# A change to a kernel

A Trainium2 kernel in raw Bass. Each change is traced through the code before it is run; then its result is given, and at the end why.

## The inputs

From the reference program:

~~~python
kernel_name = 'mk_flamingo_gated_d2_seqx_r8_3b1b01'
~~~

The reference program's inputs, by name, type and shape:

~~~text
x: float32 [16, 64, 512]
ctx_4096: float32 [16, 64, 512]
pos_BxS2: int32 [16, 64]
mask_BxSxS2_ik0: int32 [16, 64, 64]
mask_BxSxS2_ff0: float32 [16, 64, 64]
g_xattn: float32 [2]
g_ffn: float32 [2]
L0_xattn_Wq: float32 [512, 4096]
L0_xattn_Wk: float32 [512, 1024]
L0_xattn_Wv: float32 [512, 1024]
L0_xattn_Wo: float32 [4096, 512]
L0_ffn_A: float32 [8, 16, 512]
L0_ffn_B: float32 [8, 512, 16]
L0_ffn_Wr: float32 [8, 512]
L0_ffn_br: float32 [8]
L1_xattn_wq: float32 [512, 4096]
L1_xattn_wk: float32 [512, 1024]
L1_xattn_wv: float32 [512, 1024]
L1_xattn_wo: float32 [4096, 512]
L1_ffn_gate_t: int32 [1792, 512]
L1_ffn_up_t: int32 [1792, 512]
L1_ffn_down_t: int32 [512, 1792]
L1_ffn_gate_s: float32 [1792]
L1_ffn_up_s: float32 [1792]
L1_ffn_down_s: float32 [512]
~~~

## The kernel

This version passes the check below. Parts that the changes do not touch are left out, as marked.

~~~python
from contextlib import ExitStack
import concourse.bass as bass
from concourse import mybir
P = 128
F32 = mybir.dt.float32
F32R = mybir.dt.float32r
I32 = mybir.dt.int32
U8 = mybir.dt.uint8
ALU = mybir.AluOpType
ACT = mybir.ActivationFunctionType
AX_X = mybir.AxisListType.X
BATCH, SEQ, DM = 16, 64, 512
TOK = BATCH * SEQ
NT = TOK // P
KC = DM // P
HALF = TOK // 2
D = 128
NG, HPG = 8, 4
# ... lines 19 to 22 left out
FFT = FF // P
NFP = FFT // 2
RH, RR = 8, 16
# ... lines 26 to 29 left out
class Group:
    def __init__(self, added, register=None, least=1):
        self.added, self.register, self.least = added, register, least
    def __add__(self, n):
        return Group(self.added + n, self.register, self.least)
    def within(self, first, end):
        return self.register is not None or first <= self.added < end
    def number(self, per_group, c):
        c += self.added * per_group
        return c if self.register is None else self.register * per_group + c
    def count(self, per_group, c):
        assert self.register is None or (self.least + self.added) * per_group + c > 0
        return self.number(per_group, c)
# ... lines 43 to 48 left out
def ahead(g, t):
    return (g, t + 1) if t < NT - 1 else (g + 1, 0)
# ... lines 51 to 82 left out
class Norm:
    def __init__(self, nc, sems, m, name, x_res, xn_parts, ring, banks, ident):
        self.nc, self.x_res, self.xn_parts, self.ring, self.banks, self.ident = nc, x_res, xn_parts, ring, banks, ident
        self.stats, self.mv = m.sb(name + "stats", [P, 2, 6]), m.sb(name + "mv", [P, NT, 2])
        self.var_eps, self.minus_mean, self.power, self.rstd, self.shift = (
# ... lines 88 to 97 stand in the diff
    def pool_setup(self, pool):
        self.nc.gpsimd.memset(self.power[:], -0.5).then_inc(self.power_ready, 1)
        pool.wait_ge(self.power_ready, 1)
# ... lines 101 to 105 left out
    def scalar_apply(self, act, t):
        act.wait_ge(self.rstd_ready, 2 * t + 2)
        if t >= 2:
            act.wait_ge(self.tr_done, t - 1)
        self.nc.scalar.activation(self.ring[:, t % 2, :], self.x_res[:, t, :], ACT.Identity, bias=self.shift[:, t:t + 1],
                                  scale=self.rstd[:, t:t + 1]).then_inc(self.xn_ready, 1)
    def tensor_transpose(self, pe, t):
# ... lines 113 to 118 left out
        last.then_inc(self.tr_done, 1)
    def scalar_high(self, act, t):
        act.wait_ge(self.tr_done, t + 1)
        self.nc.scalar.activation(self.xn_parts[0][:, :, t * P:(t + 1) * P], by_chunk(self.banks[t % len(self.banks)][:]),
                                  ACT.Copy).then_inc(self.hi, 1)
    def vector_low(self, dve, t):
        dve.wait_ge(self.hi, t + 1)
        self.nc.vector.tensor_tensor(self.xn_parts[1][:, :, t * P:(t + 1) * P], by_chunk(self.banks[t % len(self.banks)][:]),
                                     self.xn_parts[0][:, :, t * P:(t + 1) * P].bitcast(F32), ALU.subtract).then_inc(self.lo, 1)
class Weights:
    def __init__(self, nc, m, sem, arrays):
        self.nc, self.arrays = nc, arrays
        self.wq_raw, self.wq = m.sb("wq_raw", [P, 2, KC, D]), m.parts("wq", [P, HPG, KC, D])
        self.wk_raw, self.wk = m.sb("wk_raw", [P, KC, D]), m.parts("wk", [P, KC, D])
        self.wv_raw, self.wv = m.sb("wv_raw", [P, KC, D]), m.parts("wv", [P, KC, D])
        self.wo_raw, self.wo = m.sb("wo_raw", [P, HPG, DM]), m.parts("wo", [P, HPG, DM])
# ... lines 135 to 138 left out
    def source(self, which, g, layer):
        if g.register is None:
            layer = g.added // NG
        return self.arrays[layer][which], g + -NG * layer
    def load_wq(self, sp, g, h, layer):
        w, i = self.source(0, g, layer)
        wait_count(sp, self.wq_lo, g, HPG, h - 1)
        sp.dma_start(self.wq_raw[:, h % 2], w.rearrange("(c p) n -> p c n", p=P)[:, :, bass.ds(i.number(HPG * D, h * D), D)])\
          .then_inc(self.wq_loaded[h % 2], 16)
    def load_wk(self, sp, g, layer):
        w, i = self.source(1, g, layer)
        wait_count(sp, self.wk_lo, g, 1, 0)
        sp.dma_start(self.wk_raw[:], w.rearrange("(c p) n -> p c n", p=P)[:, :, bass.ds(i.number(D, 0), D)]).then_inc(self.wk_loaded, 16)
    def load_wv(self, sp, g, layer):
        w, i = self.source(2, g, layer)
        wait_count(sp, self.wv_lo, g, 1, 0)
        sp.dma_start(self.wv_raw[:], w.rearrange("(c p) n -> p c n", p=P)[:, :, bass.ds(i.number(D, 0), D)]).then_inc(self.wv_loaded, 16)
    def load_wo(self, sp, g, layer):
        w, i = self.source(3, g, layer)
        wait_count(sp, self.wo_lo_pool, g, 2, 0)
        wait_count(sp, self.wo_lo_dve, g, 2, 0)
        sp.dma_start(self.wo_raw[:], w[bass.ds(i.number(HPG * D, 0), HPG * D), :].rearrange("(h p) n -> p h n", p=P)).then_inc(self.wo_loaded, 16)
    def high_wq(self, act, g, h):
        wait_count(act, self.wq_loaded[h % 2], g, 32, 16 * (h // 2) + 16)
        self.nc.scalar.activation(self.wq[0][:, h], self.wq_raw[:, h % 2], ACT.Copy).then_inc(self.wq_hi, 1)
    def high_wk(self, act, g):
        wait_count(act, self.wk_loaded, g, 16, 16)
        self.nc.scalar.activation(self.wk[0][:], self.wk_raw[:], ACT.Copy).then_inc(self.wk_hi, 1)
    def high_wv(self, act, g):
        wait_count(act, self.wv_loaded, g, 16, 16)
        self.nc.scalar.activation(self.wv[0][:], self.wv_raw[:], ACT.Copy).then_inc(self.wv_hi, 1)
    def high_wo(self, act, g):
        wait_count(act, self.wo_loaded, g, 16, 16)
        for h in (0, 2, 1, 3):
            self.nc.scalar.activation(self.wo[0][:, h], self.wo_raw[:, h], ACT.Copy).then_inc(self.wo_hi, 1)
    def low_wq(self, pool, g, h):
        wait_count(pool, self.wq_hi, g, HPG, h + 1)
        self.nc.gpsimd.tensor_tensor(self.wq[1][:, h], self.wq_raw[:, h % 2], self.wq[0][:, h].bitcast(F32), ALU.subtract).then_inc(self.wq_lo, 1)
    def low_wk(self, pool, g):
        wait_count(pool, self.wk_hi, g, 1, 1)
        self.nc.gpsimd.tensor_tensor(self.wk[1][:], self.wk_raw[:], self.wk[0][:].bitcast(F32), ALU.subtract).then_inc(self.wk_lo, 1)
    def low_wv(self, pool, g):
        wait_count(pool, self.wv_hi, g, 1, 1)
        self.nc.gpsimd.tensor_tensor(self.wv[1][:], self.wv_raw[:], self.wv[0][:].bitcast(F32), ALU.subtract).then_inc(self.wv_lo, 1)
    def low_wo_pool(self, pool, g):
        for i, h in enumerate((0, 1)):
            wait_count(pool, self.wo_hi, g, HPG, 2 * i + 1)
            self.nc.gpsimd.tensor_tensor(self.wo[1][:, h], self.wo_raw[:, h], self.wo[0][:, h].bitcast(F32), ALU.subtract).then_inc(self.wo_lo_pool, 1)
    def low_wo_vector(self, dve, g):
        for i, h in enumerate((2, 3)):
            wait_count(dve, self.wo_hi, g, HPG, 2 * i + 2)
            self.nc.vector.tensor_tensor(self.wo[1][:, h], self.wo_raw[:, h], self.wo[0][:, h].bitcast(F32), ALU.subtract).then_inc(self.wo_lo_dve, 1)
def load_phase(nc, sems, w, ctx_in, x_in, pos_in, tab_in, tab1_in, gx_in, gf_in, mask_in, x_res, ctx_parts, xn_parts, tables, rope1,
               x_mask, hidden, shown, gates, ident):
    with ExitStack() as c:
# ... lines 194 to 207 left out
        norm = Norm(nc, sems, m, "n0_", x_res, xn_parts, ring, [m.bank(f"ld_nt{i}") for i in range(3)], ident)
# ... lines 209 to 216 left out
        first = Group(0)
        block = c.enter_context(nc.Block())
        @block.sync
        def _(sp):
            sp.dma_start(pos_i[:], pos_in).then_inc(pos_loaded, 16)
            for t in range(NT):
                sp.dma_start(x_res[:, t, :], x_in[t * P:(t + 1) * P, :]).then_inc(x_loaded[t], 16)
                if t >= 2:
                    if t >= CTX_SLOTS:
                        sp.wait_ge(ctx_tr, t - CTX_SLOTS + 1)
                    sp.dma_start(ctx_nat[:, t % CTX_SLOTS, :], ctx_in[t * P:(t + 1) * P, :]).then_inc(ctx_loaded[t], 16)
# ... lines 228 to 241 stand in the diff
        def _(act):
            def table_out(n):
                act.wait_ge(tab_mm, n + 1)
# ... lines 245 to 249 left out
            norm.scalar_apply(act, 0)
            for t in range(NT + 2):
# ... lines 252 to 254 left out
                if t + 1 < NT:
                    norm.scalar_apply(act, t + 1)
                if t >= 2:
                    norm.scalar_high(act, t - 2)
# ... lines 259 to 275 stand in the diff
        def _(pool):
            nc.gpsimd.memset(ident[:], 0.0).then_inc(ident_zero, 1)
            pool.wait_ge(ident_zero, 1)
# ... lines 279 to 281 left out
            norm.pool_setup(pool)
            for t in range(NT):
                norm.pool_rstd(pool, t)
                if t == 5:
# ... lines 286 to 295 stand in the diff
                dve.wait_ge(ctx_hi, t + 1)
                nc.vector.tensor_tensor(ctx_parts[1][:, :, t * P:(t + 1) * P], by_chunk(tr[t % 3][:]),
                                        ctx_parts[0][:, :, t * P:(t + 1) * P].bitcast(F32), ALU.subtract).then_inc(ctx_lo, 1)
# ... lines 299 to 305 left out
            norm.vector_stats(dve, 0)
            dve.wait_ge(pos_step, 3)
            nc.vector.tensor_tensor(posf[:], posf[:], wrap, ALU.add).then_inc(pos_step, 1)
# ... lines 309 to 311 left out
            norm.vector_stats(dve, 1)
            dve.wait_ge(pos_step, 5)
            for q in range(MAX_POS // P):
                nc.vector.tensor_scalar(onehot[:, q, :], wrap, rowid[:, q:q + 1], None, ALU.is_equal).then_inc(onehot_ready, 1)
            for t in range(NT + 2):
                if t < NT:
# ... lines 318 to 325 stand in the diff
            nc.vector.tensor_scalar(shown[:], x_mask[:].bitcast(I32), 0, None, ALU.not_equal).then_inc(mask_done, 1)
        @block.tensor
        def _(pe):
            def rotary_table(pe, n):
                table, h = n // 2, n % 2
# ... lines 331 to 333 left out
                if table:
                    pe.wait_ge(tab_out, h + 1)
                steps = [(q, part) for q in range(MAX_POS // P) for part in tab_parts]
                for i, (q, part) in enumerate(steps):
                    last = nc.tensor.matmul(tb[h][:], part[:, q, table, :], onehot[:, q, h * HALF:(h + 1) * HALF],
# ... lines 339 to 341 left out
            for t in range(NT + 2):
# ... lines 343 to 349 left out
                if t >= 2:
                    norm.tensor_transpose(pe, t - 2)
                if t >= NT - 2:
                    rotary_table(pe, t - NT + 2)
class AttentionSignals:
    def __init__(self, sem):
# ... lines 356 to 361 left out
        self.probT_hi, self.probT_lo, self.oT_hi, self.oT_lo, self.acc_done = (
            sem(n) for n in ("probT_hi", "probT_lo", "oT_hi", "oT_lo", "acc_done"))
class TernaryRange:
# ... lines 365 to 371 stand in the diff
        self.nc, self.first_group, self.places, self.largest = nc, first_group, places, largest
        self.views = (down_in.rearrange("(c p) f -> p c f", p=P), gate_in.rearrange("(f p) d -> p f d", p=P), up_in.rearrange("(f p) d -> p f d", p=P))
# ... lines 374 to 377 left out
    def load(self, sp, g, t):
# ... lines 379 to 381 left out
        pair = n + 1 if n.register is not None else Group((n.added + 1) % NFP)
        for which in self.LOADS[t]:
            if which == self.GATE:
                wait_count(sp, self.looked, n, self.PER_GROUP, self.ORDER.index((self.DOWN, 1)) + 1)
# ... lines 386 to 388 left out
            if which == self.DOWN:
                place, src = self.places[0].rearrange("p (c f) -> p c f", c=KC), view[:, :, bass.ds(pair.number(2 * P, 0), 2 * P)]
            else:
                place, src = self.places[which - self.GATE].rearrange("p (f d) -> p f d", f=2), view[:, bass.ds(pair.number(2, 0), 2), :]
            sp.dma_start(place, src).then_inc(self.loaded[which], 16)
    def look(self, dve, g, t):
        if t < 2:
            g = g + -1
        if t not in self.LOOKS or not self.due(g):
            return
        n = g + -self.first_group
        for which, half in self.LOOKS[t]:
            c = self.ORDER.index((which, half))
            wait_count(dve, self.loaded[which], n, 16, 16)
            src = self.places[which == self.UP][:, half * HALF:(half + 1) * HALF]
# ... lines 404 to 410 left out
def attention_phase(nc, sems, layer, w, sig, masks, cos, sin, gate, x_res, xn_parts, ctx_parts, prefetch, int_range, ident):
    first_group, end_group = layer * NG, (layer + 1) * NG
    with ExitStack() as c:
        m = Chip(nc, c)
        name = f"a{layer}_"
        qT = m.sb(name + "qT", [P, BATCH, HPG, SEQ])
# ... lines 417 to 424 left out
        oT = m.parts(name + "oT", [P, 2, HPG, 2, SEQ])
# ... lines 426 to 429 left out
        norm = Norm(nc, sems, m, f"n{layer + 1}_" if layer == 0 else "n3_", x_res, xn_parts, rot, proj_bank, ident)
        def in_layer(g):
            return g.within(first_group, end_group)
        def weights_due(g):
            return g.within(first_group + 1, min(end_group, LAYERS * NG - 1) + 1)
        def norm_step(g, t):
            return -1 if g.register is not None else (g.added - end_group + 1) * NT + t
        def by_pool(g, t):
            return g.register is None and g.added == end_group - 1 and 1 <= t < NT - 1
# ... lines 439 to 442 left out
        def unit_at(g, t, which):
            if len(PROJ[t]) > which and in_layer(proj_group(g, t)):
# ... lines 445 to 449 left out
        def run_steps(eng, step):
# ... lines 451 to 453 left out
            body(Group(first_group - 1))
            body(Group(first_group))
            with eng.Fori(first_group + 1, end_group - 2) as g:
                body(Group(0, g, first_group + 1))
            body(Group(end_group - 2))
            body(Group(end_group - 1))
            step(Group(end_group), 2)
            step(Group(end_group), 3)
        @block.sync
        def _(sp):
            def step(g, t):
                if t == 2:
                    for h in range(2):
                        if weights_due(g + 2):
                            w.load_wq(sp, g + 2, h, layer)
                elif t == 3 and weights_due(g + 2):
                    w.load_wv(sp, g + 2, layer)
                elif t == 4 and weights_due(g + 2):
                    w.load_wk(sp, g + 2, layer)
                elif t == 0 and weights_due(g + 1):
                    w.load_wq(sp, g + 1, 2, layer)
                elif t == 1 and weights_due(g + 1):
                    w.load_wq(sp, g + 1, 3, layer)
# ... lines 477 to 482 stand in the diff
            prefetch(sp)
        @block.tensor
        def _(pe):
            def project(g, t, which):
                if (found := unit_at(g, t, which)) is None:
# ... lines 488 to 490 left out
                j = UNITS.index(unit)
# ... lines 492 to 494 left out
                elif before[0] == "x":
                    wait_count(pe, sig.v_lo, gb, 2, before[2] + 1)
                else:
                    wait_count(pe, sig.cos_done, gb, NR, ROPES.index(before) + 1)
# ... lines 499 to 503 left out
                else:
                    if kind == "q":
                        wait_count(pe, w.wq_lo, g, HPG, h + 1)
                        weights, moving = [part[:, h] for part in w.wq], xn_parts
                    elif kind == "k":
# ... lines 509 to 518 left out
            def scores(g, t):
                if not in_layer(g):
# ... lines 521 to 523 left out
                for pair in range(HPG // 2):
# ... lines 525 to 530 left out
            def transpose_probs(g, t):
                if not in_layer(g):
# ... lines 533 to 535 left out
                for pair in range(HPG // 2):
                    last = nc.tensor.transpose(t_bank[:, pair * P:(pair + 1) * P], prob[:, t % 2, pair * P:(pair + 1) * P], ident[:])
                last.then_inc(sig.t_done, 1)
            def probs_values(g, t):
                if not in_layer(g):
# ... lines 541 to 549 left out
            def output(g, t):
                if not in_layer(g):
# ... lines 552 to 557 left out
                else:
                    wait_count(pe, sig.acc_done, g, NT, t)
                for h in range(HPG):
                    for n, (a, b) in enumerate(PASSES):
                        last = nc.tensor.matmul(o_bank[:], oT[a][:, t % 2, h].rearrange("p b s -> p (b s)"), w.wo[b][:, h, :],
                                                start=(h == 0 and n == 0), stop=(h == HPG - 1 and n == 2))
                last.then_inc(sig.o_done, 1)
            def step(g, t):
                scores(*ahead(g, t))
# ... lines 567 to 572 left out
                if n == 3:
                    pe.wait_ge(sig.v_lo, 2 * end_group)
                    pe.wait_ge(sig.cos_done, NR * end_group)
                if 3 <= n < NT + 3:
                    norm.tensor_transpose(pe, n - 3)
            run_steps(pe, step)
        @block.scalar
        def _(act):
            def rotate_or_copy(g, t, which):
                if (found := unit_at(g, t, which)) is None:
# ... lines 583 to 585 left out
                bank = proj_bank[UNITS.index(unit) % 2]
                wait_count(act, sig.proj_done, g, NU, UNITS.index(unit) + 1)
                if kind == "v":
                    nc.scalar.activation(vT[:], bank[:], ACT.Copy).then_inc(sig.vT_ready, 1)
                elif kind == "x":
# ... lines 591 to 593 left out
                else:
                    r = ROPES.index(unit)
# ... lines 596 to 598 left out
            def exponentials(g, t):
                if not in_layer(g):
# ... lines 601 to 603 left out
            def probs_high(g, t):
                if not in_layer(g):
# ... lines 606 to 608 left out
            def heads_high(g, t):
                if not in_layer(g):
# ... lines 611 to 614 left out
            def scale_output(g, t):
                if by_pool(g, t):
                    if t == 1:
                        act.wait_ge(sig.rope_done, NR * end_group)
                        act.wait_ge(sig.v_lo, 2 * end_group)
                    act.wait_ge(sig.o_done, g.added * NT + t + 1)
                    if t >= 3:
                        act.wait_ge(sig.acc_done, g.added * NT + t - 1)
                    nc.scalar.activation(scaled[t % 2][:], o_bank[:], ACT.Copy, scale=gate).then_inc(o_scaled, 1)
            def split_wq(g, h):
                if weights_due(g):
                    wait_count(act, sig.proj_done, g + -1, NU, UNITS.index(("q", h, 1)) + 1)
                    w.high_wq(act, g, h)
            def split_k_or_v(g, kind):
                if weights_due(g):
                    wait_count(act, sig.proj_done, g + -1, NU, UNITS.index((kind, 0, 1)) + 1)
                    (w.high_wk if kind == "k" else w.high_wv)(act, g)
            def split_wo(g):
                if weights_due(g):
                    wait_count(act, sig.o_done, g, NT, 0)
                    w.high_wo(act, g)
            def step(g, t):
# ... lines 637 to 640 left out
                if 4 <= n < NT + 4:
                    norm.scalar_high(act, n - 4)
                probs_high(g, t)
                if 3 <= n < NT + 3:
                    norm.scalar_apply(act, n - 3)
                exponentials(*ahead(g, t))
# ... lines 647 to 649 left out
                if t == 2:
                    split_k_or_v(g + 1, "v")
                if t == 3:
# ... lines 653 to 661 stand in the diff
            def times_sin(g, t, which):
                if (found := unit_at(g, t, which)) is None or found[1][0] not in "qk":
                    return
                g, unit = found
                r = ROPES.index(unit)
                wait_count(pool, sig.rot_ready, g, 2 * NR, 2 * r + 2)
                nc.gpsimd.tensor_tensor(by_batch(rot[:, r % 2, :]), by_batch(rot[:, r % 2, :]), sin(unit[2]), ALU.mult).then_inc(sig.sin_done, 1)
            def step(g, t):
# ... lines 670 to 672 left out
                if t in SPLIT_Q and weights_due(g + SPLIT_Q[t][0]):
                    w.low_wq(pool, g + SPLIT_Q[t][0], SPLIT_Q[t][1])
                if t == 2 and weights_due(g + 1):
                    w.low_wv(pool, g + 1)
                if t == 3 and weights_due(g + 1):
# ... lines 678 to 692 stand in the diff
            def rotary_or_low(g, t, which):
                if (found := unit_at(g, t, which)) is None:
                    return
                g, unit = found
                kind, _, half = unit
                bank = proj_bank[UNITS.index(unit) % 2]
# ... lines 699 to 705 left out
                r = ROPES.index(unit)
                wait_count(dve, sig.rot_ready, g, 2 * NR, 2 * r + 2)
                wait_count(dve, sig.rope_done, g, NR, r)
                nc.vector.tensor_tensor(by_batch(qcos[:]), by_batch(bank[:]), cos(half), ALU.mult).then_inc(sig.cos_done, 1)
                wait_count(dve, sig.cos_done, g, NR, r + 1)
# ... lines 711 to 717 stand in the diff
                both_pairs = [P, 2, 2 * SEQ]
                pairs = sc[:].rearrange("p (a n) -> p a n", a=2)
                bank = s_bank[:, 0:256].rearrange("p (a n) -> p a n", a=2)
                def for_tile(mask):
                    return mask[:, b, :].rearrange("p b k -> p (b k)").unsqueeze(1).to_broadcast(both_pairs)
                wait_count(dve, sig.exp_ready, g, NT, t)
                wait_count(dve, sig.s_done, g, NT, t + 1)
                if len(masks) == 2:
                    nc.vector.scalar_tensor_tensor(out=pairs, in0=bank, scalar=SCALE, in1=for_tile(masks[0]),
                                                   op0=ALU.mult, op1=ALU.mult).then_inc(sig.s_read, 1)
                    wait_count(dve, sig.s_read, g, NT, t + 1)
                    nc.vector.scalar_tensor_tensor(out=pairs, in0=for_tile(masks[1]), scalar=-1e9, in1=pairs,
                                                   op0=ALU.mult, op1=ALU.add).then_inc(sig.s_masked, 1)
                    wait_count(dve, sig.s_masked, g, NT, t + 1)
                else:
                    nc.vector.scalar_tensor_tensor(out=pairs, in0=bank, scalar=SCALE, in1=for_tile(masks[0]),
                                                   op0=ALU.mult, op1=ALU.add).then_inc(sig.s_read, 1)
                    wait_count(dve, sig.s_read, g, NT, t + 1)
                rows = [P, 4, SEQ]
                sc4 = by_batch(sc[:])
                pr4 = by_batch(prob[:, t % 2, :])
# ... lines 739 to 750 stand in the diff
                wait_count(dve, sig.probT_hi, g, NT, t + 1)
                nc.vector.tensor_tensor(probT[1][:, t % 2, :], t_bank[:, 0:256], probT[0][:, t % 2, :].bitcast(F32), ALU.subtract)\
                  .then_inc(sig.probT_lo, 1)
            def heads_low(g, t):
                if not in_layer(g):
# ... lines 756 to 760 left out
            def accumulate(g, t):
                if not in_layer(g) or by_pool(g, t):
                    return
                wait_count(dve, sig.o_done, g, NT, t + 1)
                nc.vector.scalar_tensor_tensor(out=x_res[:, t, :], in0=o_bank[:], scalar=gate, in1=x_res[:, t, :],
                                               op0=ALU.mult, op1=ALU.add).then_inc(sig.acc_done, 1)
            def step(g, t):
                n = norm_step(g, t)
                gb, tb = back(g, t)
# ... lines 770 to 791 stand in the diff
    HT = NT // 2
    with ExitStack() as c:
# ... lines 794 to 796 left out
        low = m.sb("lr_low", [P, NT, RD + RH])
# ... lines 798 to 807 left out
        norm = Norm(nc, sems, m, "n2_", x_res, xn_parts, ring, tr, ident)
        wt_tr, wt_hi, wt_lo, bT_ready, low_mm, low_out, chain, exp_done, lowS_ready, lt_tr, lt_out, o_done, acc_done, gate_ready, mask_loaded = (
            sems("lr_" + n) for n in ("wt_tr", "wt_hi", "wt_lo", "bT", "low_mm", "low_out", "chain", "exp", "lowS", "lt_tr", "lt_out", "o_done",
                                      "acc", "gate", "mask"))
# ... lines 812 to 825 left out
        def _(pe):
# ... lines 827 to 844 left out
            for t in range(NT + 3):
# ... lines 846 to 850 left out
                if 1 <= t <= NT:
# ... lines 852 to 855 left out
                    if u >= 2:
                        pe.wait_ge(acc_done, u - 1)
                    nc.tensor.matmul(o_bank[u % 2][:], lowT[:, u % 2, :], bT[:], start=True, stop=True).then_inc(o_done, 1)
                if t >= 3:
                    norm.tensor_transpose(pe, t - 3)
        @block.scalar
        def _(act):
# ... lines 863 to 867 left out
            for t in range(NT):
                act.wait_ge(low_mm, t + 1)
                nc.scalar.activation(low[:, t, :], lo_bank[t % 2][:, 0:RD + RH], ACT.Copy).then_inc(low_out, 1)
# ... lines 871 to 873 left out
            for t in range(NT + 3):
                if 2 <= t < NT + 2:
                    norm.scalar_apply(act, t - 2)
# ... lines 877 to 881 left out
                if t >= 3:
                    norm.scalar_high(act, t - 3)
        @block.gpsimd
        def _(pool):
            norm.pool_setup(pool)
            for t in range(NT):
                norm.pool_rstd(pool, t)
        @block.vector
        def _(dve):
# ... lines 891 to 894 left out
            for half in range(2):
# ... lines 896 to 898 left out
                nc.vector.tensor_tensor(logit[:, tiles], low[:, tiles, RD:RD + RH], br.unsqueeze(1).to_broadcast(block_shape), ALU.add)\
# ... lines 900 to 913 left out
                nc.vector.tensor_tensor(lowS[:, tiles].rearrange("p t (h r) -> p t h r", r=RR),
                                        low[:, tiles, 0:RD].rearrange("p t (h r) -> p t h r", r=RR),
                                        score[:, tiles].unsqueeze(3).to_broadcast([P, HT, RH, RR]), ALU.mult).then_inc(lowS_ready, 1)
            dve.wait_ge(gate_ready, 1)
            for t in range(NT + 2):
                if t < NT:
                    dve.wait_ge(o_done, t + 1)
                    nc.vector.scalar_tensor_tensor(out=x_res[:, t, :], in0=o_bank[t % 2][:], scalar=gate[:, 0:1], in1=x_res[:, t, :],
                                                   op0=ALU.mult, op1=ALU.add).then_inc(acc_done, 1)
                if t < NT:
                    dve.wait_ge(acc_done, t + 1)
                    norm.vector_stats(dve, t)
                if t >= 2:
                    norm.vector_low(dve, t - 2)
# ... lines 928 to 930 left out
def ternary_phase(nc, sems, gate_in, up_in, down_in, down_s_in, first_pair, scales_nat, largest, prefetched, x_res,
                  xn_parts, gates, out, ident):
    with ExitStack() as c:
# ... lines 934 to 940 left out
        silu = m.sb("silu", [P, 2, HALF])
        hid = m.sb("hid", [P, 2, HALF])
        acc = m.sb("acc", [P, NT, DM])
        scales = m.sb("ff_scales", [P, 2, FFT])
# ... lines 945 to 949 left out
        u_bank = [m.bank(f"ff_u{i}") for i in range(2)]
        d_bank = [m.bank(f"ff_d{i}") for i in range(2)]
# ... lines 952 to 965 stand in the diff
        class Pair(Group):
            def valid(self):
                return self.register is not None or 0 <= self.added < NFP
        def run_pairs(eng, iteration):
            iteration(Pair(0))
            with eng.Fori(1, NFP - 1) as i:
                iteration(Pair(0, i))
            iteration(Pair(NFP - 1))
        def nxt(i, n=1):
            return Pair(i.added + n, i.register, i.least)
        @block.sync
        def _(sp):
            def load(i):
                if not i.valid():
                    return
                wait_count(sp, cast, i, 3, 0)
                for n, view in enumerate((gate_v, up_v)):
                    if i.register is not None or i.added > 0:
# ... lines 984 to 987 left out
            sp.dma_start(down_s[:], down_s_in.unsqueeze(0).to_broadcast([P, DM])).then_inc(down_s_loaded, 16)
            load(Pair(1))
# ... lines 990 to 996 stand in the diff
        def _(pe):
            def transpose(i, n, plan=WIDE):
# ... lines 999 to 1001 left out
                wait_count(pe, cast, i, 3, w + 1)
# ... lines 1003 to 1009 left out
                last.then_inc(tr_done, 1)
            def products(i, n, plan):
                f, half = UNITS_FF[n]
                wait_count(pe, plan.split, i, len(TR), 2 * f + 2)
                wait_count(pe, hid_ready, i, 4, n - 1)
# ... lines 1015 to 1020 left out
                last.then_inc(prod_done, 1)
            def down(i, first_tile, plan):
# ... lines 1023 to 1025 left out
                wait_count(pe, h_lo, i, 4, 2 * (first_tile // (NT // 2)) + 2)
                for t in range(first_tile, first_tile + 2):
                    wait_count(pe, acc_done, i, NT, t - 1)
# ... lines 1029 to 1032 left out
                    last.then_inc(d_done, 1)
            def iteration(i, plan):
# ... lines 1035 to 1043 left out
                if i.register is None and i.added == NFP - 1:
# ... lines 1045 to 1053 left out
            def feed_forward(plan):
                run_pairs(pe, lambda i: iteration(i, plan))
                down(Pair(NFP - 1), 4, plan)
                down(Pair(NFP - 1), 6, plan)
            pe.wait_ge(widest_done, 1)
            nc.tensor.transpose(d_bank[1][0:1, 0:P], widest[:], ident[:]).then_inc(widest_tr, 1)
# ... lines 1060 to 1065 left out
            pe.wait_ge(widest_done, 3)
# ... lines 1067 to 1072 left out
        def _(act):
            def high_part(i, n):
                if not i.valid():
                    return
                w, f = TR[n]
                wait_count(act, tr_done, i, len(TR), n + 1)
                nc.scalar.activation(w_parts[w][0][:, f, :], tr[n % 2][:], ACT.Copy).then_inc(w_hi, 1)
            def silu_of(i, n):
                f = UNITS_FF[n][0]
                wait_count(act, pair_scale_ready, i, 1, 1)
                wait_count(act, prod_done, i, 4, n + 1)
                nc.scalar.activation(silu[:, n % 2, :], g_bank[n % 2][:], ACT.Silu, scale=pair_scale[:, f:f + 1]).then_inc(silu_ready, 1)
            def hidden_high(i, n):
                f, half = UNITS_FF[n]
                wait_count(act, hid_ready, i, 4, n + 1)
                wait_count(act, d_done, i, NT, NT // 2 * (half + 1) - NT)
                nc.scalar.activation(hid_parts[0][:, f, half * HALF:(half + 1) * HALF], hid[:, n % 2, :], ACT.Copy).then_inc(h_hi, 1)
# ... lines 1090 to 1098 stand in the diff
                hidden_high(i, 1)
                silu_of(i, 2)
                hidden_high(i, 2)
                if not (i.register is None and i.added == NFP - 1):
                    high_part(nxt(i), 0)
                    high_part(nxt(i), 1)
                silu_of(i, 3)
                hidden_high(i, 3)
            act.wait_ge(scales_tr, 1)
            nc.scalar.activation(scales[:], d_bank[0][:, 0:2 * FFT].rearrange("p (n f) -> p n f", n=2), ACT.Copy).then_inc(scales_ready, 1)
# ... lines 1109 to 1114 stand in the diff
            nc.gpsimd.memset(acc[:], 0.0).then_inc(acc_zero, 1)
            pool.wait_ge(down_s_ready, 1)
            for t in range(NT):
                pool.wait_ge(acc_done, NT * (NFP - 2) + t + 1)
# ... lines 1119 to 1124 stand in the diff
                wait_count(dve, loaded[n], i, 16, 16 if n == 2 else 0)
                wait_count(dve, tr_done, i, len(TR), (-2, -2, 0)[n])
                first = n < 2 and i.register is None and i.added == 0
                nc.vector.tensor_copy(nat[:, n], first_pair[n] if first else nat_i[:, n]).then_inc(cast, 1)
            def low_of_weights(i, n):
# ... lines 1130 to 1132 left out
                wait_count(dve, w_hi, i, len(TR), n + 1)
                nc.vector.tensor_tensor(w_parts[w][1][:, f, :], tr[n % 2][:], w_parts[w][0][:, f, :].bitcast(F32), ALU.subtract).then_inc(w_lo, 1)
# ... lines 1135 to 1137 left out
            def hidden_product(i, n):
                f, half = UNITS_FF[n]
                wait_count(dve, silu_ready, i, 4, n + 1)
                wait_count(dve, h_lo, i, 4, n - 1)
                scale = scales[:, 1, bass.ds(i.number(2, f), 1)]
                nc.vector.scalar_tensor_tensor(out=hid[:, n % 2, :], in0=u_bank[n % 2][:], scalar=scale, in1=silu[:, n % 2, :],
                                               op0=ALU.mult, op1=ALU.mult).then_inc(hid_ready, 1)
            def hidden_low(i, n):
                f, half = UNITS_FF[n]
                cols = slice(half * HALF, (half + 1) * HALF)
                wait_count(dve, h_hi, i, 4, n + 1)
                nc.vector.tensor_tensor(hid_parts[1][:, f, cols], hid[:, n % 2, :], hid_parts[0][:, f, cols].bitcast(F32),
                                        ALU.subtract).then_inc(h_lo, 1)
            def accumulate(i, t):
                if not i.valid():
                    return
                wait_count(dve, d_done, i, NT, t + 1)
                if not (i.register is None and i.added == NFP - 1):
                    nc.vector.tensor_tensor(acc[:, t, :], d_bank[t % 2][:], acc[:, t, :], ALU.add).then_inc(acc_done, 1)
                    return
# ... lines 1158 to 1164 stand in the diff
                    if plan is WIDE:
                        low_of_weights(i, n)
                hidden_product(i, 0)
# ... lines 1168 to 1195 left out
            nc.vector.reduce_max(widest[:], largest[:, 0, :], AX_X).then_inc(widest_done, 1)
# ... lines 1197 to 1199 left out
            dve.wait_ge(widest_tr, 1)
            nc.vector.reduce_max(row_max[:], d_bank[1][0:1, 0:P], AX_X).then_inc(widest_done, 1)
            dve.wait_ge(widest_done, 2)
            nc.vector.tensor_scalar(wide[:], row_max[:], EXACT_IN_HIGH_PART, None, ALU.is_gt).then_inc(widest_done, 1)
            def feed_forward(plan):
                if plan is WIDE:
# ... lines 1206 to 1208 left out
                for t in range(4, NT):
                    accumulate(Pair(NFP - 1), t)
            cast_to_float(Pair(0), 2)
            dve.wait_ge(down_s_loaded, 16)
            nc.vector.tensor_scalar(down_sg[:], down_s[:], gates[:, 3:4], None, ALU.mult).then_inc(down_s_ready, 1)
            dve.wait_ge(scales_ready, 1)
            dve.wait_ge(acc_zero, 1)
            dve.wait_ge(down_s_ready, 1)
            dve.wait_ge(widest_done, 3)
# ... lines 1218 to 1222 left out
def flamingo(nc, a, out):
    with ExitStack() as c:
# ... lines 1225 to 1236 left out
        x_res = m.sb("x_res", [P, NT, DM])
# ... lines 1238 to 1264 left out
        with ExitStack() as during_attention:
# ... lines 1266 to 1270 left out
            load_phase(nc, sems, w, a["ctx_4096"].rearrange("b s d -> (b s) d"), a["x"].rearrange("b s d -> (b s) d"),
                       a["pos_BxS2"].rearrange("b s -> (b s)").unsqueeze(0).to_broadcast([P, TOK]), a["tables"], a["table1"],
                       a["g_xattn"].unsqueeze(0).to_broadcast([P, 2]), a["g_ffn"].unsqueeze(0).to_broadcast([P, 2]),
                       a["mask_BxSxS2_ik0"], x_res, ctx_parts, xn_parts, tables, rope1, x_mask, hidden, shown, gates, ident)
            phase_ends()
            attention_phase(nc, sems, 0, w, sig, (shown, hidden), half_of(0), half_of(1), gates[:, 0:1], x_res, xn_parts, ctx_parts,
                            prefetch_low_rank, None, ident)
            phase_ends()
            low_rank_phase(nc, sems, a_nat, wr_nat, b_nat, br, prefetched, a["mask_BxSxS2_ff0"], x_mask, x_res, xn_parts, gates, ident)
            phase_ends()
            int_range = TernaryRange(nc, lasting_sem, NG, integers, largest, gate_in, up_in, down_in)
            attention_phase(nc, sems, 1, w, sig, (x_mask,), every_batch(0), every_batch(1), gates[:, 1:2], x_res, xn_parts, ctx_parts,
# ... lines 1283 to 1313 left out
~~~

## The check

Each version is built for the chip and then run in the instruction-level simulator with its race detector on. The run must end, and the outputs must be finite and agree with the reference within bounds. A version can fail by a data race, a semaphore race, a deadlock, NaN or inf, wrong values, a read of memory that it has not written, or a refusal by the build. The simulator fills memory that was never written with NaN and refuses most reads of bytes that still belong to an earlier tile. The race detector takes semaphore waits and drains, with what follows from them, as order. Queue order serves between TensorE's matmuls and transposes, except in the row-tile case below; on another engine it does not order a compute instruction's write after an earlier compute instruction's read, whatever the distance. It also counts as data races, when nothing orders them, two engines on one PSUM bank and 32-partition quadrant, reads included; two matmuls from different row tiles of one tiling mode into one bank and quadrant; and two Pool instructions in which different Q7 cores both read or both write the same 16 partitions, the cores being counted from each operand's start partition. A wait on an engine's compute instruction covers its earlier compute instructions. Most reads of SBUF or PSUM bytes last written under another tensor's name are refused, padding included.

## Change 1, to the kernel above

~~~diff
--- before.py
+++ after.py
@@ -88,10 +88,16 @@
             m.sb(name + n, [P, NT]) for n in ("var_eps", "minus_mean", "power", "rstd", "shift"))
         self.stats_done, self.aggr_done, self.eps_done, self.power_ready, self.rstd_ready, self.xn_ready, self.tr_done, self.hi, self.lo = (
             sems(name + n) for n in ("stats", "aggr", "eps", "power", "rstd", "xn", "tr", "hi", "lo"))
-    def vector_stats(self, dve, t):
+    def vector_stats(self, dve, t, low=None):
         self.nc.vector.bn_stats(self.stats[:, t % 2, :], self.x_res[:, t, :]).then_inc(self.stats_done, 1)
+        if low is not None and low >= 0:
+            self.vector_low(dve, low)
+        self.vector_aggregate(dve, t)
+        self.vector_variance(dve, t)
+    def vector_aggregate(self, dve, t):
         dve.wait_ge(self.stats_done, t + 1)
         self.nc.vector.bn_aggr(self.mv[:, t, :], self.stats[:, t % 2, :]).then_inc(self.aggr_done, 1)
+    def vector_variance(self, dve, t):
         dve.wait_ge(self.aggr_done, t + 1)
         self.nc.vector.tensor_scalar(self.var_eps[:, t:t + 1], self.mv[:, t, 1:2], EPS, None, ALU.add).then_inc(self.eps_done, 1)
         self.nc.vector.tensor_scalar(self.minus_mean[:, t:t + 1], self.mv[:, t, 0:1], -1.0, None, ALU.mult).then_inc(self.eps_done, 1)
@@ -228,14 +234,13 @@
                 if t == 3:
                     sp.dma_start(tab[:], tab_in).then_inc(tab_loaded, 16)
             w.load_wq(sp, first, 0, 0)
+            w.load_wq(sp, first, 1, 0)
             w.load_wk(sp, first, 0)
             w.load_wv(sp, first, 0)
-            w.load_wq(sp, first, 1, 0)
             for half in range(2):
                 sp.dma_start(x_mask[half * SEQ:(half + 1) * SEQ].bitcast(I32), mask_in.rearrange("b q k -> q b k")).then_inc(mask_loaded, 16)
             w.load_wo(sp, first, 0)
             w.load_wq(sp, first, 2, 0)
-            w.load_wq(sp, first, 3, 0)
             sp.dma_start(rope1[:], tab1_in).then_inc(rope_loaded, 16)
             sp.wait_ge(rope_loaded, 16)
         @block.scalar
@@ -259,17 +264,11 @@
                 if t == 3:
                     act.wait_ge(tab_loaded, 16)
                     nc.scalar.activation(tab_parts[0][:], tab[:], ACT.Copy).then_inc(tab_hi_ready, 1)
-                if t in (6, 9):
-                    w.high_wq(act, first, (6, 9).index(t))
+                if t == 6:
+                    w.high_wq(act, first, 0)
                 if t >= NT - 1:
                     table_out(t - NT + 1)
-                if t == 7:
-                    w.high_wk(act, first)
-                if t == 8:
-                    w.high_wv(act, first)
             table_out(3)
-            w.high_wq(act, first, 2)
-            w.high_wq(act, first, 3)
             act.wait_ge(gate_loaded, 32)
             nc.scalar.activation(gates[:], gate_raw[:], ACT.Tanh).then_inc(gate_done, 1)
         @block.gpsimd
@@ -286,10 +285,6 @@
                     pool.wait_ge(tab_hi_ready, 1)
                     nc.gpsimd.tensor_tensor(tab_parts[1][:], tab[:], tab_parts[0][:].bitcast(F32), ALU.subtract).then_inc(tab_lo_ready, 1)
             w.low_wq(pool, first, 0)
-            w.low_wk(pool, first)
-            w.low_wv(pool, first)
-            for h in range(1, HPG):
-                w.low_wq(pool, first, h)
         @block.vector
         def _(dve):
             def low_ctx(t):
@@ -318,8 +313,8 @@
                     low_ctx(t)
                 if t + 2 < NT:
                     dve.wait_ge(x_loaded[t + 2], 16)
-                    norm.vector_stats(dve, t + 2)
-                if t >= 2:
+                    norm.vector_stats(dve, t + 2, t - 2)
+                else:
                     norm.vector_low(dve, t - 2)
             dve.wait_ge(mask_loaded, 32)
             nc.vector.tensor_scalar(hidden[:], x_mask[:].bitcast(I32), 0, None, ALU.is_equal).then_inc(mask_done, 1)
@@ -365,7 +360,7 @@
     DOWN, GATE, UP = range(3)
     GROUPS = NFP
     LOADS = {2: (DOWN, UP), 6: (GATE,)}
-    LOOKS = {3: ((DOWN, 0),), 5: ((DOWN, 1), (UP, 0)), 6: ((UP, 1),), 7: ((GATE, 0),), 1: ((GATE, 1),)}
+    LOOKS = {4: ((DOWN, 0),), 5: ((DOWN, 1), (UP, 0)), 7: ((UP, 1), (GATE, 0)), 0: ((GATE, 1),)}
     ORDER = sum(LOOKS.values(), ())
     PER_GROUP = len(ORDER)
     def __init__(self, nc, sem, first_group, places, largest, gate_in, up_in, down_in):
@@ -477,6 +472,8 @@
                     w.load_wo(sp, g + 1, layer)
                 if int_range:
                     int_range.load(sp, g, t)
+            if layer == 0:
+                w.load_wq(sp, Group(0), 3, layer)
             run_steps(sp, step)
             if layer == 0:
                 sp.wait_ge(sig.rope_done, end_group * NR)
@@ -653,9 +650,19 @@
                     split_k_or_v(g + 1, "k")
                 if t == 0:
                     split_wo(g)
+                if g.register is None and g.added == -1:
+                    first_splits(t)
                 scale_output(gb, tb)
+            def first_splits(t):
+                if t in (2, 3):
+                    w.high_wq(act, Group(0), t)
+                elif t == 4:
+                    w.high_wv(act, Group(0))
+                elif t == 5:
+                    w.high_wo(act, Group(0))
             if layer == 0:
-                w.high_wo(act, Group(0))
+                w.high_wq(act, Group(0), 1)
+                w.high_wk(act, Group(0))
             run_steps(act, step)
         @block.gpsimd
         def _(pool):
@@ -678,15 +685,27 @@
                     w.low_wk(pool, g + 1)
                 if t == 0 and weights_due(g):
                     w.low_wo_pool(pool, g)
+                if g.register is None and g.added == -1:
+                    first_splits(t)
                 n = norm_step(g, t)
                 if 2 <= n < NT + 2:
                     norm.pool_rstd(pool, n - 2)
                 if by_pool(gb, tb):
                     pool.wait_ge(o_scaled, tb)
                     nc.gpsimd.tensor_tensor(x_res[:, tb, :], scaled[tb % 2][:], x_res[:, tb, :], ALU.add).then_inc(sig.acc_done, 1)
+            def first_splits(t):
+                if t == 2:
+                    w.low_wq(pool, Group(0), 2)
+                    w.low_wk(pool, Group(0))
+                elif t == 3:
+                    w.low_wq(pool, Group(0), 3)
+                elif t == 4:
+                    w.low_wv(pool, Group(0))
+                elif t == 5:
+                    w.low_wo_pool(pool, Group(0))
             norm.pool_setup(pool)
             if layer == 0:
-                w.low_wo_pool(pool, Group(0))
+                w.low_wq(pool, Group(0), 1)
             run_steps(pool, step)
         @block.vector
         def _(dve):
@@ -711,7 +730,14 @@
                 wait_count(dve, sig.sin_done, g, NR, r + 1)
                 wait_count(dve, sig.s_done, g + -1, NT, NT // 2 * (half + 1))
                 nc.vector.tensor_tensor(heads_of(unit), by_batch(qcos[:]), by_batch(rot[:, r % 2, :]), ALU.add).then_inc(sig.rope_done, 1)
-            def softmax(g, t):
+            def softmax(g, t, n):
+                low, stats = 4 <= n < NT + 4, 2 <= n < NT + 2
+                if stats and not in_layer(g):
+                    dve.wait_ge(sig.acc_done, (end_group - 1) * NT + n - 1)
+                    norm.vector_stats(dve, n - 2, n - 4)
+                    return
+                if low and not in_layer(g):
+                    norm.vector_low(dve, n - 4)
                 if not in_layer(g):
                     return
                 b = slice(2 * t, 2 * t + 2)
@@ -739,12 +765,21 @@
                 nc.vector.reduce_max(mx[:], sc4, AX_X).then_inc(sig.mx_ready, 1)
                 wait_count(dve, sig.mx_ready, g, NT, t + 1)
                 nc.vector.tensor_tensor(sc4, sc4, mx[:].unsqueeze(2).to_broadcast(rows), ALU.subtract).then_inc(sig.shifted, 1)
+                if low:
+                    norm.vector_low(dve, n - 4)
                 wait_count(dve, sig.exp_ready, g, NT, t + 1)
                 nc.vector.reduce_sum(total[:], pr4, AX_X).then_inc(sig.total_ready, 1)
+                if stats:
+                    dve.wait_ge(sig.acc_done, (end_group - 1) * NT + n - 1)
+                    nc.vector.bn_stats(norm.stats[:, n % 2, :], x_res[:, n - 2, :]).then_inc(norm.stats_done, 1)
                 wait_count(dve, sig.total_ready, g, NT, t + 1)
                 nc.vector.reciprocal(inv[:], total[:]).then_inc(sig.inv_ready, 1)
+                if stats:
+                    norm.vector_aggregate(dve, n - 2)
                 wait_count(dve, sig.inv_ready, g, NT, t + 1)
                 nc.vector.tensor_tensor(pr4, pr4, inv[:].unsqueeze(2).to_broadcast(rows), ALU.mult).then_inc(sig.prob_ready, 1)
+                if stats:
+                    norm.vector_variance(dve, n - 2)
             def probs_low(g, t):
                 if not in_layer(g):
                     return
@@ -770,22 +805,17 @@
                 heads_low(gb, tb)
                 rotary_or_low(gb, tb, 1)
                 probs_low(g, t)
-                softmax(*ahead(g, t))
+                softmax(*ahead(g, t), n)
                 rotary_or_low(g, t, 0)
-                if 4 <= n < NT + 4:
-                    norm.vector_low(dve, n - 4)
-                if 2 <= n < NT + 2:
-                    dve.wait_ge(sig.acc_done, (end_group - 1) * NT + n - 1)
-                    norm.vector_stats(dve, n - 2)
                 accumulate(gb, tb)
                 if t == 0 and weights_due(g):
                     w.low_wo_vector(dve, g)
+                if t == 6 and g.register is None and g.added == -1:
+                    w.low_wo_vector(dve, Group(0))
                 if int_range:
                     int_range.look(dve, g, t)
             if int_range:
                 int_range.setup(dve)
-            if layer == 0:
-                w.low_wo_vector(dve, Group(0))
             run_steps(dve, step)
 def low_rank_phase(nc, sems, a_nat, wr_nat, b_nat, br, prefetched, mask_in, x_mask, x_res, xn_parts, gates, ident):
     RD = RH * RR
@@ -952,14 +982,15 @@
         loaded = [sems(f"ff_loaded{i}") for i in range(3)]
         scales_tr, scales_ready, down_s_loaded, pair_scale_ready = (
             sems("ff_" + n) for n in ("scales_tr", "scales_ready", "down_s", "pair_scale"))
-        cast, tr_done, w_hi, w_lo, prod_done, silu_ready, hid_ready, h_hi, h_lo, d_done, acc_done, acc_zero, down_s_ready, others_added, widest_done, widest_tr, final, written = (
+        cast, tr_done, w_hi, w_lo, prod_done, silu_ready, hid_ready, h_hi, h_lo, d_done, acc_done, acc_zero, down_s_ready, others_added, widest_done, widest_tr, table_loaded, final, final_pool, written = (
             sems("ff_" + n) for n in ("cast", "tr", "w_hi", "w_lo", "prod", "silu", "hid", "h_hi", "h_lo", "d", "acc", "acc_zero", "down_s_ready", "others", "widest",
-                                      "widest_tr", "final", "written"))
+                                      "widest_tr", "table", "final", "final_pool", "written"))
         gate_v = gate_in.rearrange("(f p) d -> p f d", p=P)
         up_v = up_in.rearrange("(f p) d -> p f d", p=P)
         down_v = down_in.rearrange("(c p) f -> p c f", p=P)
         TR = [(0, 0), (1, 0), (0, 1), (1, 1), (2, 0), (2, 1)]
         UNITS_FF = [(0, 0), (1, 0), (0, 1), (1, 1)]
+        BY_POOL = (1, 3, 5)
         WIDE = Plan(PASSES, PASSES, w_lo)
         NARROW = Plan(PASSES[0:2], (PASSES[0], PASSES[2]), w_hi)
         block = c.enter_context(nc.Block())
@@ -990,7 +1021,10 @@
             with sp.Fori(1, NFP - 1) as i:
                 load(Pair(1, i))
             for t in range(NT):
-                sp.wait_ge(final, t + 1)
+                if t in BY_POOL:
+                    sp.wait_ge(final_pool, BY_POOL.index(t) + 1)
+                else:
+                    sp.wait_ge(final, [u for u in range(NT) if u not in BY_POOL].index(t) + 1)
                 sp.dma_start(out[t * P:(t + 1) * P, :], x_res[:, t, :]).then_inc(written, 16)
             sp.wait_ge(written, 16 * NT)
         @block.tensor
@@ -1090,9 +1124,14 @@
             def iteration(i):
                 nc.scalar.activation(pair_scale[:], scales[:, 0, bass.ds(i.number(2, 0), 2)], ACT.Copy).then_inc(pair_scale_ready, 1)
                 silu_of(i, 0)
-                hidden_high(i, 0)
-                high_part(i, 2)
-                high_part(i, 3)
+                if i.register is None and i.added == 0:
+                    high_part(i, 2)
+                    high_part(i, 3)
+                    hidden_high(i, 0)
+                else:
+                    hidden_high(i, 0)
+                    high_part(i, 2)
+                    high_part(i, 3)
                 high_part(i, 4)
                 high_part(i, 5)
                 silu_of(i, 1)
@@ -1109,6 +1148,8 @@
             act.wait_ge(scales_ready, 1)
             high_part(Pair(0), 0)
             high_part(Pair(0), 1)
+            nc.scalar.activation(silu[:, 1, 0:1], scales[:, 0, 0:1], ACT.Silu).then_inc(table_loaded, 1)
+            act.wait_ge(table_loaded, 1)
             run_pairs(act, iteration)
         @block.gpsimd
         def _(pool):
@@ -1119,6 +1160,10 @@
                 nc.gpsimd.tensor_tensor(acc[:, t, :], acc[:, t, :], down_sg[:], ALU.mult).then_inc(others_added, 1)
                 pool.wait_ge(others_added, 2 * t + 1)
                 nc.gpsimd.tensor_tensor(x_res[:, t, :], acc[:, t, :], x_res[:, t, :], ALU.add).then_inc(others_added, 1)
+            for t in BY_POOL:
+                pool.wait_ge(others_added, 2 * t + 2)
+                pool.wait_ge(acc_done, NT * (NFP - 1) + t + 1)
+                nc.gpsimd.tensor_tensor(x_res[:, t, :], acc[:, t, :], x_res[:, t, :], ALU.add).then_inc(final_pool, 1)
         @block.vector
         def _(dve):
             def cast_to_float(i, n):
@@ -1158,7 +1203,8 @@
                 dve.wait_ge(others_added, 2 * t + 2)
                 nc.vector.tensor_tensor(acc[:, t, :], d_bank[t % 2][:], down_sg[:], ALU.mult).then_inc(acc_done, 1)
                 dve.wait_ge(acc_done, NT * (NFP - 1) + t + 1)
-                nc.vector.tensor_tensor(x_res[:, t, :], acc[:, t, :], x_res[:, t, :], ALU.add).then_inc(final, 1)
+                if t not in BY_POOL:
+                    nc.vector.tensor_tensor(x_res[:, t, :], acc[:, t, :], x_res[:, t, :], ALU.add).then_inc(final, 1)
             def iteration(i, plan):
                 last = i.register is None and i.added == NFP - 1
                 def low_part(i, n):
~~~

### Trace

1. Hunks in order.
   - Norm: `vector_stats` is split into stats, aggregate and variance, with an optional `vector_low` in between.
   - Load sync: wq head 1 is loaded earlier and head 3 leaves the phase.
   - Load scalar and Pool: only head 0 of wq is split; k, v and q1 to q3 leave.
   - Load vector: `vector_stats(t + 2, t - 2)`, else `vector_low(t - 2)`.
   - LOOKS: new step numbers.
   - Attention sync: wq head 3 is loaded first.
   - Attention scalar, Pool and vector: `first_splits` for group 0, and norm work inside `softmax`.
   - Ternary phase: semaphores `table_loaded` and `final_pool`; tiles 1, 3, 5 finished by Pool; scalar order changed for pair 0; a one-column Silu.

2. Load norm. At t=0 and 1 the low index is -2 and -1, so nothing is emitted. At t=2..5 tiles 0..3 go low, and at t=6..9 the else branch takes 4..7. Each of the eight tiles is done once. Does `vector_low(t-2)` before aggregate(t+2) close a cycle? `hi` for t-2 comes from scalar trip t, after `scalar_apply(t + 1)`. That needs the variance of tile t+1, issued by Vector in trip t-1. No cycle. For `stats[:, t % 2]`, the aggregate of t-2 was waited on by `aggr_done` before the slot is rewritten.

3. Weight loads, group 0. Head 1 waits for `wq_lo` >= 0 and head 2 for 1, met by Pool's `w.low_wq(pool, first, 0)`. Head 3 in attention waits for 2, met by the new `w.low_wq(pool, Group(0), 1)` before Pool's steps. `wq_loaded[1]` goes 16 then 32; `high_wq` waits for 16 (h=1) and 32 (h=3). The second DMA is issued only after low 1, so the two increments never mix. Nothing waits in the load phase for q1, q2, k or v, and their consumers wait on the persistent weight semaphores.

4. Step numbering. Norm needs n up to NT+3=11, and only steps 2 and 3 of Group(end) are listed after the bodies. So a body must run t=2..7 and then (g+1, 0) and (g+1, 1); its own lines are left out. Body(-1) then gives first_splits t=2,3,4,5 with `added == -1`. Layer 1 starts at group 7 and never matches. `wq_hi` in group 0: head 0, head 1, head 2 at t=2, head 3 at t=3; Pool follows the same order. Sync at (-1, 2) loads group 1 heads 0 and 1 with waits 3 and 4, met by Pool at t=2 and t=3. `load_wv` of group 1 waits for `wv_lo` 1 (Pool t=4), and `load_wk` for `wk_lo` 1 (Pool t=2). These close.

5. Could PE need k or v of group 0 before `first_splits` supplies it, while scalar sits in `rotate_or_copy` of the same step? PROJ, SPLIT_Q and UNITS are left out. The steady schedule splits k of the next group at t=3, and group 0's `low_wk` comes at t=2, which is earlier. v is steadily split at t=2 but here at t=4, so a v unit of the next group projected at step 3, or as the first unit of step 4, would hang. Steady state also has v of half 1 projected by step 2, and v of the next group is used only from its tile 0 on. Printed lines show no v unit at step 3 or 4. Whether SPLIT_Q has a (2, 0) entry at t=3 is likewise unprinted. This stays a residual risk.

6. wo: scalar emits highs at t=5, Pool lows at t=5 and Vector lows at t=6. `weights_due(0)` is false, so the regular split does not repeat them. Counts are `wo_lo_pool` 2 and `wo_lo_dve` 2 for group 0, as `load_wo` of group 1 expects.

7. Softmax, layer 0, end=8. At step (7,2) n=2: stats of tile 0 wait for `acc_done` 57, Vector's accumulate in the preceding step. At (7,3) the wait is 58, for Pool's tile 1. This wait now comes before `rotary_or_low(g, t, 0)`. Pool needs `o_scaled`, and scalar's `scale_output` for tile 1 at its step 2 waits for `rope_done` NR*8 and `v_lo` 16. Can a rope or v unit be left in Vector's step 3, which=0? Scalar would have to rotate it in its step 3, yet it is blocked in step 2, so the passing code would already hang. A which=1 unit of step 2 is served by `rotary_or_low(gb, tb, 1)` before softmax. Closed.

8. n=4..6: `vector_low(n-4)` sits before the `exp_ready` wait. `hi` for n-4 is issued in scalar step n ahead of exponentials and needs the transpose of PE step n-1. `scalar_apply(n-3)` needs the rstd of Pool step n-1, fed by Vector step n-1. No cycle. At (7,7) `ahead` gives (8,0), outside the layer, so `vector_stats(5, 3)` runs. n=8,9 give stats 6,7 with lows 4,5, and n=10,11 give lows 6,7. All tiles appear once. Tile 7's accumulate is at n=8 and its stats are at n=9 with wait 64. The slot `n % 2` equals `(n-2) % 2`, which `vector_aggregate(n-2)` reads.

9. LOOKS. ORDER is still DOWN0, DOWN1, UP0, UP1, GATE0, GATE1. The gate load at t=6 waits for DOWN1, looked at t=5. GATE0 at t=7 waits for that load. GATE1 at t=0 is charged to g-1 by `if t < 2`, before the DOWN load at t=2. The UP1 delay to 7 precedes the next UP load at t=2.

10. Ternary scalar. The Silu into `silu[:, 1, 0:1]` reads `scales` after `scales_ready` and is waited on before `silu_of(i, 1)` rewrites the slot. For pair 0, highs 2 and 3 need transposes 2 and 3, whose banks were released by highs 0 and 1, and in the WIDE plan by lows 0 and 1. PE's `products` 1 needs split 4, after these transposes. Vector's `hidden_low(0)` is only delayed. The remaining PE lines are left out, but no printed wait leads from transpose 3 back to `h_hi` 1.

11. Final tiles. Pool's first loop ends at `others_added` 16. For t=1 it waits for 4 and for `acc_done` NT*(NFP-1)+2, Vector's write of acc tile 1. Vector skips x_res there, so each tile has one final writer. Sync waits: tiles 0,2,4,6,7 use `final` 1..5 and tiles 1,3,5 use `final_pool` 1..3, each raised in order by one engine. Pool's operands are all SBUF, as the Trainium skill's PSUM page requires. Its x_res read after its own write has a semaphore wait, on `others_added`. No cycle: Vector's last accumulates need only the first Pool loop.

12. Weighing. No printed line gives a fault. The riskiest new access is the bn_stats read of x_res inside softmax, closed by `dve.wait_ge(sig.acc_done, (end_group - 1) * NT + n - 1)`. The main remaining risk is a hang from the group 0 splits against the unprinted projection order. The forecast is a pass.

Verdict before the run: it passes the check (chance of passing: 77 in 100).

### Result

The version passed the check.

## Why change 1 passed

A near version deadlocked:

~~~text
DeadlockException: Deadlock detected!
simulate(): machine quiescent with 31 timeline(s) still parked — deadlock:
  core 0 I-131: parked on SemWait { wait: SyncWait { sync_type: semaphore, id: 144, ant_name: Some("n0_rstd"), wait_mode: sem_ge_imm, wait_value: Some(16), wait_reg: None }, receive_overhead_ns: 4 }
  core 0 I-196: parked on SemWait { wait: SyncWait { sync_type: semaphore, id: 106, ant_name: Some("wq_hi"), wait_mode: sem_ge_imm, wait_value: Some(1), wait_reg: None }, receive_overhead_ns: 35 }
[cut]
~~~

From that version to this one:

~~~diff
--- before.py
+++ after.py
@@ -285,6 +285,5 @@
                     pool.wait_ge(tab_hi_ready, 1)
                     nc.gpsimd.tensor_tensor(tab_parts[1][:], tab[:], tab_parts[0][:].bitcast(F32), ALU.subtract).then_inc(tab_lo_ready, 1)
-                if t == 6:
-                    w.low_wq(pool, first, 0)
+            w.low_wq(pool, first, 0)
         @block.vector
         def _(dve):
~~~

The place closest to breaking is the load phase, where Scalar and Pool each need the other. In Scalar's trip t=6, `norm.scalar_apply(act, t + 1)` comes first and waits for `rstd_ready` 2*7+2 = 16. Only afterwards does `if t == 6:` issue `w.high_wq(act, first, 0)`, which raises `wq_hi` to 1.

Pool's `w.low_wq(pool, first, 0)` waits for that 1. In this version it stands after Pool's loop, so `norm.pool_rstd(pool, 7)` has already been issued. Scalar's wait can then be met, the high part follows, and Pool's low part follows that.

The near version put `low_wq` inside the loop under `if t == 6:`. Pool then stopped on `wq_hi` >= 1 before its trip 7, the trip that brings `n0_rstd` to 16. Scalar stopped on `n0_rstd` >= 16 before raising `wq_hi`. The message prints both ends: I-131 parked on `n0_rstd` 16 and I-196 parked on `wq_hi` 1. The moved line is the only difference.

The deciding rule comes from the code: each engine issues its own stream in order, so a wait must not stand ahead of an instruction that its own producer needs. The SBUF, PSUM and engine pages are not needed.

On a chip. No chip run of this version is shown, and a pass in the simulator leaves that open.

The trace in hindsight. The forecast was right. Steps 7, 8 and 11 did most of the work, with counts that hold on recount: 57, 58 and 64 for `acc_done`, 16 for `others_added`. The trace missed the tightest spot: steps 2 and 3 take the norm order and the weight counts separately and never set `w.low_wq(pool, first, 0)` against `scalar_apply` of tile 7 and its wait for 16. Step 5 left the group 0 splits open because the projection order is left out. The passing run settles that doubt for the simulator, as it does, on the path that ran, step 10's reliance on left-out PE lines. Step 4 inferred the body's steps, and step 7 the offset of `back`, from left-out lines.

To carry over. When weight splits are moved among engine streams that also run a norm pipeline, set each moved wait beside the norm waits on both engines and check that its producer does not first need a later trip of the waiting engine.
